# A change to a kernel

A Trainium2 kernel in raw Bass. Each change is traced through the code before it is run; then its result is given, and at the end why.

## The inputs

From the reference program:

~~~python
kernel_name = 'mk_decoder_preln_d2_seqx_r8_e7a213'
~~~

The reference program's inputs, by name, type and shape:

~~~text
x: float32 [2, 512, 128]
ctx_1024: float32 [2, 77, 128]
mask_BxSxS2_bk1: bool [2, 512, 77]
mask_Bx1x1xS2_if1: int32 [2, 1, 1, 77]
L0_attn_W_in: float32 [384, 128]
L0_attn_W_out: float32 [128, 128]
L0_attn_W_g1: float32 [128, 128]
L0_attn_W_g2: float32 [128, 128]
L0_attn_ln_w: float32 [128]
L0_xattn_Wq: float32 [128, 128]
L0_xattn_bq: float32 [128]
L0_xattn_Wk: float32 [128, 128]
L0_xattn_bk: float32 [128]
L0_xattn_Wv: float32 [128, 128]
L0_xattn_bv: float32 [128]
L0_xattn_Wo: float32 [128, 128]
L0_xattn_bo: float32 [128]
L0_ffn_Wr: float32 [128, 8]
L0_ffn_br: float32 [8]
L0_ffn_W1: float32 [8, 128, 256]
L0_ffn_W3: float32 [8, 128, 256]
L0_ffn_W2: float32 [8, 256, 128]
L1_attn_Wq: float32 [128, 128]
L1_attn_bq: float32 [128]
L1_attn_Wk: float32 [128, 128]
L1_attn_bk: float32 [128]
L1_attn_Wv: float32 [128, 128]
L1_attn_bv: float32 [128]
L1_xattn_Wq: float32 [128, 128]
L1_xattn_bq: float32 [128]
L1_xattn_Wk: float32 [128, 128]
L1_xattn_bk: float32 [128]
L1_xattn_Wv: float32 [128, 128]
L1_xattn_bv: float32 [128]
L1_xattn_Wo: float32 [128, 128]
L1_xattn_bo: float32 [128]
L1_ffn_Wr: float32 [128, 8]
L1_ffn_W1: float32 [8, 128, 512]
L1_ffn_b1: float32 [8, 512]
L1_ffn_W2: float32 [8, 512, 128]
L1_ffn_b2: float32 [8, 128]
~~~

## The kernel

This version passes the check below. Parts that the changes do not touch are left out, as marked.

~~~python
from collections import namedtuple
from contextlib import ExitStack
import numpy as np
import concourse.bass as bass
from concourse import mybir
ALU = mybir.AluOpType
# ... lines 7 to 12 stand in the diff
U8 = mybir.dt.uint8
B, S, D = 2, 512, 128
P = 128
TPB = S // P
NT = B * TPB
KEYS, H, HD = 77, 16, 8
HK = H * KEYS
NCH = -(-HK // P)
LASTR = HK - (NCH - 1) * P
NHC = 3
E0, I0 = 8, 256
C0 = I0 // P
E1, I1 = 8, 512
C1 = I1 // P
CAP = int(S / E1 * 1.25)
# ... lines 28 to 35 stand in the diff
LN_X, LN_GLA, LN_X0, LN_F0, LN_ATT, LN_X1, LN_F1 = range(7)
LN_AT = {kb: n for n, kb in enumerate([
    (LN_X, 0), (LN_X, 1), (LN_GLA, 0), (LN_GLA, 1), (LN_X0, 0), (LN_X0, 1), (LN_F0, 0), (LN_F0, 1),
    (LN_ATT, 0), (LN_X1, 0), (LN_ATT, 1), (LN_X1, 1), (LN_F1, 0), (LN_F1, 1)])}
# ... lines 40 to 45 stand in the diff
A_COLS = (S, S, 2 * P)
A_PLACE = {0: (0, 0), 1: (1, 0), 3: (1, 3 * P), 2: (2, 0)}
A_BANK = ((5, 5, 5, 5, 5, 5, 5), (5, 3, 4, 5, 6, 3, 5))
def columns(*parts):
    at, out = 0, {}
    for name, n in parts:
        out[name] = (at, n)
        at += n
    return out, at
EARLY, EARLY_N = columns(("win", 3 * D), ("wg1", D), ("wg2", D), ("wout", D), ("lnw", 1), ("ident", P))
GLA_MASK_N = LEVELS * P
WORK, WORK_N = columns(
    ("wv0", D), ("wv1", D), ("wk0", D), ("wk1", D), ("ctx0", 3 * KEYS), ("ctx1", 3 * KEYS),
    ("wq0", D), ("wo0", D), ("wq1", D), ("wo1", D), ("aq", D), ("ak", D), ("av", D),
    ("wr0", E0), ("wr1", E1),
# ... lines 61 to 69 stand in the diff
        def sb(name, shape, dt=F32):
            return ctx.enter_context(nc.sbuf_tensor(name, shape, dt))
        X = sb("X", [P, NT, D])
        N = sb("N", [P, NT, D])
# ... lines 74 to 76 left out
        half_sb = sb("half_sb", [P, HALF_N], mybir.dt.uint16)
        ffn1_sb = sb("ffn1_sb", [P, E1, 2, I1])
# ... lines 79 to 83 left out
        def wk(name, lo=0, n=None):
            at, size = WORK[name]
            return work_sb[:, at + lo:at + (size if n is None else lo + n)]
        def ea(name, lo=0, n=None):
            at, size = EARLY[name]
            return early_sb[:, at + lo:at + (size if n is None else lo + n)]
# ... lines 90 to 96 stand in the diff
        dpT = region_a[0:CAP, 0:B * E1 * S].rearrange("p (b e t) -> p b e t", b=B, e=E1)
# ... lines 98 to 119 stand in the diff
        heads = sb("heads", [P, H, HD])
        headsT = sb("headsT", [P, P])
        logits = sb("logits", [P, NT, E0])
# ... lines 123 to 128 left out
        selh = sb("selh", [P, NT, E1], BF16)
        slot = sb("slot", [P, NT, E1])
        late = 8 * NT * P
        gact = region_a[:, late:late + 2 * S].rearrange("p (i t) -> p i t", i=2)
        hid = region_a[:, late + 2 * S:late + 2 * S + 2 * C0 * S].rearrange("p (i c t) -> p i c t", i=2, c=C0)
        akT = region_a[:, 0:NT * P]
        aqT = region_a[:, 2 * NT * P:3 * NT * P]
        av_sb = region_a[:, NT * P:2 * NT * P].rearrange("p (j d) -> p j d", j=NT)
        expo = region_a[:, 3 * NT * P:3 * NT * P + B * 3 * S].rearrange("p (b k t) -> p b k t", b=B, k=3)
        amax = sb("amax", [P, B, 4])
        gmax = sb("gmax", [P, B])
        nmax = sb("nmax", [P, B])
# ... lines 141 to 157 stand in the diff
        a_q a_k a_qk a_v av_ready a_score a_raw a_pmax a_max a_gmax a_nmax a_exp a_sum a_gsum a_rtot a_pv x_att
        b_shift b_exp b_sum b_rec b_prob selp selh pos slot disp wdisp xd xd_ready dpT dpT_ready
        h_mm h_ready y_mm y_ready comb final""".split()
# ... lines 161 to 163 left out
        seq = lambda t, b: t[:, b * S:(b + 1) * S]
        ident = ea("ident")
        def total(level, b):
            if level == 0:
                return seq(decay, b)
# ... lines 169 to 174 stand in the diff
            sp.dma_start(early_sb[:, :], early).then_inc(s.early_in, 16)
            sp.dma_start(X[:, TPB:NT, :], x[1].rearrange("(j p) d -> p j d", p=P)).then_inc(s.x_in1, 16)
            sp.dma_start(glam[:, 0:GLA_MASK_N], glamask).then_inc(s.glam_in, 16)
            sp.dma_start(work_sb[:, :], work).then_inc(s.work_in, 16)
            sp.wait_ge(s.work_in, 16)
# ... lines 180 to 185 stand in the diff
                             X[:, b * TPB:(b + 1) * TPB, :]).then_inc(s.out_done, 16)
            sp.wait_ge(s.out_done, 16 * B)
        @block.gpsimd
        def _(pool):
            pool.dma_start(half_sb[:, :], half).then_inc(s.half_in, 16)
            pool.dma_start(padmask_sb[:, :], padmask).then_inc(s.masks_in, 16)
            pool.dma_start(keymask_sb[:, :], keymask).then_inc(s.masks_in, 16)
            pool.dma_start(keyrows_sb[:, :, :], keyrows).then_inc(s.masks_in, 16)
            pool.memset(A, 0.0).then_inc(s.A_zero, 1)
            for lv in range(1, LEVELS):
                for b in range(B):
# ... lines 197 to 202 left out
                    pool.tensor_tensor(total(lv, b), t[:, :, 0], t[:, :, 1], ALU.mult).then_inc(s.tot_step, 1)
                    pool.wait_ge(s.level_mm, B * lv + b + 1)
                    seg = 1 << (lv - 1)
# ... lines 206 to 220 stand in the diff
                bo = wk("bo1" if l else "bo0").rearrange("p (one d) -> p one d", one=1).broadcast_to([P, TPB, D])
                pool.tensor_tensor(xs, xs, bo, ALU.add).then_inc(s.x_bias, 1)
            def attention(b):
# ... lines 224 to 226 left out
                pool.partition_all_reduce(gsum[:, b:b + 1], asum[:, b, 3:4], P, bass.bass_isa.ReduceOp.add).then_inc(s.a_gsum, 1)
# ... lines 228 to 233 left out
            for j in range(NT):
                pool.wait_ge(s.disp, j + 1)
                if j == 0:
                    pool.wait_ge(s.pT, 3 * 2 * NT)
                pool.tensor_tensor(
                    wdisp[:, j, :, :], disp[:, j, :, :],
                    coef[:, j, :].rearrange("p (e one) -> p e one", one=1).broadcast_to([P, E1, CAP]),
                    ALU.mult).then_inc(s.wdisp, 1)
        @block.scalar
        def _(act):
            def ln_rstd(k, b):
# ... lines 245 to 248 left out
                act.activation(logvar[:, :], moments[:, :, 1], ACT.Ln, bias=tiny[:, 0:1]).then_inc(s.logvar, 1)
                act.wait_ge(s.logvar, i + 1)
                act.activation(rstd[:, :], logvar[:, :], ACT.Exp, scale=-0.5).then_inc(s.rstd, 1)
            def ln_out(k, b, scale=1.0):
                act.wait_ge(s.turned, LN_AT[k, b] + 1)
                act.activation(seq(nT, b), bank[7][:, :], ACT.Copy, scale=scale).then_inc(s.nT, 1)
            act.wait_ge(s.setup, 1)
# ... lines 256 to 259 left out
            for b in range(B):
                act.wait_ge(s.p_lg, b + 1)
                act.activation(seq(decay, b), bank[1][:, :], ACT.Sigmoid).then_inc(s.f_ready, 1)
                act.activation(seq(ks, b), bank[1][:, :], ACT.Sigmoid, scale=-1.0).then_inc(s.k_ready, 1)
                act.wait_ge(s.p_q, b + 1)
                act.activation(seq(sig, b), bank[0][:, :], ACT.Sigmoid).then_inc(s.sigq, 1)
                act.wait_ge(s.p_g1, b + 1)
                act.copy(seq(g1T, b), bank[2][:, :]).then_inc(s.g1_ready, 1)
                act.wait_ge(s.p_v, b + 1)
                act.copy(seq(v, b), bank[3][:, :]).then_inc(s.v_ready, 1)
                act.wait_ge(s.p_gate, b + 1)
# ... lines 271 to 278 stand in the diff
                act.wait_ge(s.khat_T, b + 1)
                act.copy(seq(khat, b)[:, 0:3 * P], bank[2 * b][:, 0:3 * P]).then_inc(s.khat_ready, 1)
            for b in range(B):
                ln_rstd(LN_GLA, b)
# ... lines 283 to 289 stand in the diff
                    act.activation(seq(aqT, b), bank[A_BANK[b][0]][:, :], ACT.Identity, bias=wk("abq")).then_inc(s.a_q, 1)
                elif part == 1:
                    act.wait_ge(s.a_qk, 2 * b + 2)
                    act.activation(seq(akT, b), bank[A_BANK[b][1]][:, :], ACT.Identity, bias=wk("abk")).then_inc(s.a_k, 1)
                elif part < 5:
                    k = part - 2
                    act.wait_ge(s.a_score, 3 * b + k + 1)
                    act.copy(expo[:, b, k, 0:A_COLS[k]], bank[A_BANK[b][3 + k]][:, 0:A_COLS[k]]).then_inc(s.a_raw, 1)
                else:
# ... lines 299 to 301 left out
                    for k, n in enumerate(A_COLS):
                        act.activation(expo[:, b, k, 0:n], expo[:, b, k, 0:n], ACT.Exp, bias=nmax[:, b:b + 1],
# ... lines 304 to 308 left out
            def cross(l):
                for i in range(NT + 2):
# ... lines 311 to 324 left out
                    for k in range(3):
                        if k == 2 and i >= 2:
                            g = l * NT + i - 2
                            act.wait_ge(s.hT, g + 1)
                            act.activation(headsT[:, :], bank[7][:, 0:P], ACT.Identity, bias=wk(f"bv{l}")).then_inc(s.hT_ready, 1)
                        if 1 <= i <= NT:
                            g = l * NT + i - 1
                            if g and k == 0:
                                act.wait_ge(s.pv, g)
                            act.wait_ge(s.pT, 3 * g + k + 1)
                            pt = bank[3 + (3 * g + k) % 2]
                            if k < 2:
                                act.copy(ptT[:, 4 * k:4 * k + 4, :].rearrange("p c q -> p (c q)"), pt[:, :]).then_inc(s.pT_ready, 1)
                            else:
                                act.copy(ptT[:, 8, :], pt[:, 0:P])
                                act.copy(ptT[0:LASTR, 9, :], pt[0:LASTR, P:2 * P]).then_inc(s.pT_ready, 1)
                    if i < NT:
                        g = l * NT + i
                        act.wait_ge(s.probs_ready, 3 * g + 3)
                        act.activation(probs[:, g % 2, :], probs[:, g % 2, :], ACT.Exp, scale=XSCALE).then_inc(s.exp_ready, 1)
# ... lines 345 to 409 left out
            def dispatched(b):
                for hf_ in range(2):
                    act.wait_ge(s.xd, 2 * b + hf_ + 1)
                    act.copy(xd[:, 4 * hf_:4 * hf_ + 4, b, :],
                             bank[hf_][:, 0:4 * CAP].rearrange("p (e c) -> p e c", e=4)).then_inc(s.xd_ready, 1)
# ... lines 415 to 419 left out
            for n in range(E1 * B):
                e, b = n // B, n % B
                act.wait_ge(s.dpT, n + 1)
                act.copy(dpT[:, b, e, :], bank[b][0:CAP, :]).then_inc(s.dpT_ready, 1)
        @block.vector
        def _(dve):
# ... lines 426 to 448 left out
            dve.memset(tiny[:, :], EPS).then_inc(s.setup, 1)
# ... lines 450 to 453 left out
            for b in range(B):
                dve.wait_ge(s.sigq, b + 1)
                dve.tensor_tensor(seq(qp, b), bank[0][:, :], seq(sig, b), ALU.mult).then_inc(s.q_ready, 1)
            dve.wait_ge(s.glam_in, 16)
            dve.wait_ge(s.A_zero, 1)
            for lv in range(LEVELS):
                for b in range(B):
                    i = B * lv + b
                    dve.wait_ge(s.level_mm, i + 1)
                    if lv == 0:
                        dve.wait_ge(s.f_ready, b + 1)
                        dve.tensor_tensor(seq(qp, b), seq(qp, b), seq(decay, b), ALU.mult).then_inc(s.qp_step, 1)
                    else:
# ... lines 467 to 473 left out
                        dve.tensor_tensor(qv, qv, left, ALU.mult).then_inc(s.qp_step, 1)
# ... lines 475 to 480 left out
            for c in range(3):
                for b in range(B):
                    dve.wait_ge(s.upd, 3 * (b + 1))
# ... lines 484 to 486 left out
                    else:
# ... lines 488 to 490 left out
                        dve.scalar_tensor_tensor(out=state[:, b, c, :], in0=state[:, b, c - 1, :],
                                                 scalar=total(LEVELS - 1, b)[:, c:c + 1], in1=u,
                                                 op0=ALU.mult, op1=ALU.add).then_inc(s.state_ready, 1)
# ... lines 494 to 500 stand in the diff
                dve.tensor_tensor(
                    rowm1[:, b, :].rearrange("p (c h) -> p c h", c=NCH),
# ... lines 503 to 511 stand in the diff
                dve.wait_ge(s.gate_ready, b + 1)
                dve.tensor_tensor(seq(og, b), bank[5 + b][:, :], seq(gate, b), ALU.mult).then_inc(s.og_ready, 1)
                dve.wait_ge(s.og_ready, b + 1)
                ln(LN_GLA, b, ogv)
            dve.wait_ge(s.rowm, 1 + B)
            for b in range(B):
                dve.wait_ge(s.vrep, b + 1)
                for l in range(2):
                    m = wk("rowmask") if l == 0 else rowm1[:, b, :]
                    m = m.rearrange("p (n one) -> p n one", one=1)
                    pv = bank[VREP_BANK[b]][:, 0:NCH * 2 * NHC * HD].rearrange("p (c l n) -> p c l n", c=NCH, l=2)[:, :, l, :]
                    dve.tensor_tensor(
                        vblk[:, l, b, :, 0:HD].rearrange("p (c h) f -> p c h f", c=NCH),
                        pv.rearrange("p c (h f) -> p c h f", h=NHC),
                        m.broadcast_to([P, NCH * NHC, HD]).rearrange("p (c h) f -> p c h f", c=NCH), ALU.mult)
                    dve.tensor_copy(vblk[:, l, b, :, HD:HD + 1], m).then_inc(s.vb_ready, 1)
                if b == 0:
                    add_gla = lambda b: dve.tensor_tensor(
                        X[:, b * TPB:(b + 1) * TPB, :].rearrange("p j d -> p (j d)"),
                        X[:, b * TPB:(b + 1) * TPB, :].rearrange("p j d -> p (j d)"), bank[2 * b][:, :], ALU.add)
                    dve.wait_ge(s.p_out, 1)
                    add_gla(0).then_inc(s.x_gla, 1)
                    dve.wait_ge(s.x_gla, 1)
                    ln_moments(LN_X0, 0, X)
# ... lines 536 to 541 stand in the diff
                dve.wait_ge(s.r_mm, n + 1)
                lg = bank[5][:, 0:TPB * E0].rearrange("p (j e) -> p j e", j=TPB)
                if k == 0:
                    dve.tensor_tensor(logits[:, tb, :], lg, wk("br0").rearrange("p (one e) -> p one e", one=1).broadcast_to([P, TPB, E0]),
                                      ALU.add).then_inc(s.logit, 1)
# ... lines 547 to 553 left out
                if k == 0:
                    dve.tensor_tensor(two[:, 0, tb], top[:, tb, 1], top[:, tb, 0], ALU.subtract).then_inc(s.diff, 1)
                else:
                    dve.tensor_tensor(coef[:, tb, :], logits[:, tb, :], top[:, tb, 0:1].broadcast_to([P, TPB, E1]),
                                      ALU.subtract).then_inc(s.b_shift, 1)
# ... lines 559 to 569 left out
            def softmax_two(b):
                tb = slice(b * TPB, (b + 1) * TPB)
                dve.wait_ge(s.ediff, b + 1)
                dve.tensor_scalar(two[:, 2, tb], two[:, 1, tb], 1.0, None, ALU.add).then_inc(s.one, 1)
                dve.wait_ge(s.one, b + 1)
                dve.reciprocal(two[:, 0, tb], two[:, 2, tb]).then_inc(s.w1, 1)
                dve.wait_ge(s.w1, b + 1)
                dve.tensor_tensor(two[:, 2, tb], two[:, 0, tb], two[:, 1, tb], ALU.mult).then_inc(s.w2, 1)
# ... lines 578 to 583 left out
                dve.tensor_tensor(coef[:, tb, :], sel[:, 0, tb, :], sel[:, 1, tb, :], ALU.add).then_inc(s.coef, 1)
            def chosen(b):
                tb = slice(b * TPB, (b + 1) * TPB)
                dve.tensor_tensor(selh[:, tb, :], sel[:, 0, tb, :], sel[:, 1, tb, :], ALU.add).then_inc(s.selh, 1)
            def softmax_all(b):
                tb = slice(b * TPB, (b + 1) * TPB)
                dve.wait_ge(s.b_exp, b + 1)
                dve.tensor_reduce(two[:, 0, tb], coef[:, tb, :], AX.X, ALU.add).then_inc(s.b_sum, 1)
# ... lines 592 to 594 left out
                dve.tensor_tensor(coef[:, tb, :], coef[:, tb, :], two[:, 1, tb].rearrange("p (j one) -> p j one", one=1).broadcast_to([P, TPB, E1]),
                                  ALU.mult).then_inc(s.b_prob, 1)
# ... lines 597 to 599 left out
                dve.scalar_tensor_tensor(out=slot[:, tb, :], in0=selh[:, tb, :], scalar=-BIG,
                                         in1=bank[5][:, 0:TPB * E1].rearrange("p (j e) -> p j e", j=TPB),
                                         op0=ALU.mult, op1=ALU.add).then_inc(s.slot, 1)
                dve.wait_ge(s.slot, b + 1)
                for j in range(b * TPB, (b + 1) * TPB):
                    dve.tensor_tensor(disp[:, j, :, :],
                                      wk("slots").rearrange("p (one c) -> p one c", one=1).broadcast_to([P, E1, CAP]),
                                      slot[:, j, :].rearrange("p (e one) -> p e one", one=1).broadcast_to([P, E1, CAP]),
                                      ALU.is_equal).then_inc(s.disp, 1)
            def attention(b, part):
                if part == 0:
                    dve.wait_ge(s.a_v, b + 1)
                    dve.tensor_tensor(av_sb[:, b * TPB:(b + 1) * TPB, :], bank[A_BANK[b][2]][:, :].rearrange("p (j d) -> p j d", j=TPB),
                                      wk("abv").rearrange("p (one d) -> p one d", one=1).broadcast_to([P, TPB, D]),
                                      ALU.add).then_inc(s.av_ready, 1)
# ... lines 615 to 620 left out
                elif part == 2:
                    dve.wait_ge(s.a_exp, 3 * b + 3)
                    dve.tensor_reduce(asum[:, b, 3:4], asum[:, b, 0:3], AX.X, ALU.add).then_inc(s.a_sum, 1)
                else:
# ... lines 625 to 629 left out
                    dve.scalar_tensor_tensor(out=xs, in0=bank[A_BANK[b][6]][:, :], scalar=rtot[:, b:b + 1], in1=xs,
                                             op0=ALU.mult, op1=ALU.add).then_inc(s.x_att, 1)
            def cross(l):
                for i in range(NT + 2):
                    if l == 1 and i == NT + 1:
                        softmax_all(0)
                    if i < NT:
                        g = l * NT + i
                        if g >= 2:
# ... lines 639 to 651 stand in the diff
                        pvv = bank[6][:, 0:H * (HD + 1)].rearrange("p (h f) -> p h f", h=H)
                        if g:
                            dve.wait_ge(s.heads_r, g)
                        dve.reciprocal(rsum[:, :], pvv[:, :, HD]).then_inc(s.rsum_r, 1)
                        dve.wait_ge(s.rsum_r, g + 1)
                        if g:
                            dve.wait_ge(s.hT, g)
                        dve.tensor_tensor(heads[:, :, :], pvv[:, :, 0:HD],
                                          rsum[:, :].rearrange("p (h one) -> p h one", one=1).broadcast_to([P, H, HD]),
                                          ALU.mult).then_inc(s.heads_r, 1)
                    if i >= 2:
# ... lines 663 to 665 left out
                        dve.tensor_tensor(X[:, i - 2, :], X[:, i - 2, :], bank[7][:, P:2 * P], ALU.add).then_inc(s.x_res, 1)
# ... lines 667 to 679 left out
                    else:
# ... lines 681 to 683 left out
                        if i == 1:
                            attention(1, 2)
                        if i == 2:
                            attention(1, 3)
                            dve.wait_ge(s.x_att, B)
                            ln(LN_X1, 1, X)
                        if i == 5:
                            dve.wait_ge(s.x_res, NT + TPB)
                            ln_moments(LN_F1, 0, X)
                        if i == 6:
                            ln_norm(LN_F1, 0, X)
# ... lines 695 to 702 left out
            for i in range(len(UNITS) + 1):
                if i < len(UNITS):
                    for c in range(C0):
# ... lines 706 to 709 left out
                        dve.tensor_tensor(hid[:, i % 2, c, :], bank[2 * (u % 2) + 1][:, :], gact[:, u % 2, :], ALU.mult).then_inc(s.hid, 1)
# ... lines 711 to 733 left out
                if i == E0 + 5:
                    attention(0, 2)
                    attention(0, 3)
                    dve.wait_ge(s.x_att, 1)
# ... lines 738 to 743 stand in the diff
            dve.wait_ge(s.x_res, 2 * NT)
            ln(LN_F1, 1, X)
# ... lines 746 to 748 left out
            for e in range(E1 + 1):
                if e < E1:
                    for c in range(C1):
                        q = e * C1 + c
# ... lines 753 to 755 left out
                        last = dve.tensor_scalar(h1[:, e % 2, c, :], bank[2 + c // 2][:, (c % 2) * B * CAP:(c % 2 + 1) * B * CAP],
# ... lines 757 to 759 left out
                if e >= 1:
                    for b in range(B):
# ... lines 762 to 765 left out
                        dve.tensor_tensor(y1[:, (e - 1) % 2, b, :], bank[4 + b][0:CAP, 0:D],
                                          wk("b2", (e - 1) * D, D)[0:CAP, :], ALU.add).then_inc(s.y_ready, 1)
            for b in range(B):
                dve.wait_ge(s.comb, E1 + b)
                xs = X[:, b * TPB:(b + 1) * TPB, :].rearrange("p j d -> p (j d)")
                dve.tensor_tensor(xs, xs, bank[6 + b][:, :], ALU.add).then_inc(s.final, 1)
        @block.tensor
        def _(pe):
            def mm(o, l, r, start=True, stop=True, **kw):
                return pe.matmul(o, lhsT=l, rhs=r, start=start, stop=stop, **kw)
# ... lines 776 to 789 left out
            for b in range(B):
# ... lines 791 to 793 left out
                mm(bank[1][:, :], ea("win", 2 * D, D), seq(nT, b)).then_inc(s.p_lg, 1)
                if b:
                    pe.wait_ge(s.q_ready, b)
                mm(bank[0][:, :], ea("win", D, D), seq(nT, b)).then_inc(s.p_q, 1)
                if b:
                    pe.wait_ge(s.g1_ready, b)
                mm(bank[2][:, :], ea("wg1"), seq(nT, b)).then_inc(s.p_g1, 1)
# ... lines 801 to 813 left out
            for lv in range(LEVELS):
                for b in range(B):
# ... lines 816 to 826 left out
                    for j in range(TPB):
                        t = b * TPB + j
                        last = mm(bank[LEVEL_BANK[lv % 2][b]][:, j * P:(j + 1) * P], tile(ks, t), tile(qp, t))
                    last.then_inc(s.level_mm, 1)
                both = work_sb[:, WORK["ctx0"][0]:WORK["ctx0"][0] + 6 * KEYS].rearrange("p (b n) -> p b n", b=B)
                if lv == 0:
# ... lines 833 to 839 stand in the diff
                    pe.wait_ge(s.v_ready, B)
                    pe.wait_ge(s.k_ready, B)
                    wv = work_sb[:, WORK["wv0"][0]:WORK["wv0"][0] + 2 * D].rearrange("p (l d) -> p l d", l=2)
                    for c in range(NCH):
                        n = 2 * NHC * HD
                        last = mm(bank[VREP_BANK[b]][:, c * n:(c + 1) * n].rearrange("p (l f) -> p l f", l=2),
                                  both[:, b, P * c % KEYS:P * c % KEYS + P], wv[:, :, HLO[c] * HD:(HLO[c] + NHC) * HD])
                    last.then_inc(s.vrep, 1)
            pe.wait_ge(s.q_ready, B)
            pe.wait_ge(s.kT_ready, 1)
# ... lines 850 to 854 left out
            for b in range(B):
                pe.wait_ge(s.khat_ready, b + 1)
                for c in range(3):
                    mm(bank[2 * b][:, c * P:(c + 1) * P], tile(khat, b * TPB + c), tile(v, b * TPB + c)).then_inc(s.upd, 1)
# ... lines 859 to 876 left out
            def query(l, b):
                turned(LN_X1 if l else LN_X0, b)
                mm(bank[5][:, :], wk(f"wq{l}"), seq(nT, b)).then_inc(s.q_mm, 1)
# ... lines 880 to 884 left out
            def attention(b, part):
                o = bank[A_BANK[b][part]]
                if part == 0:
                    turned(LN_ATT, b)
                    mm(o[:, :], wk("aq"), seq(nT, b)).then_inc(s.a_qk, 1)
                elif part == 1:
                    if b == 0:
                        pe.wait_ge(s.a_q, b + 1)
                    mm(o[:, :], wk("ak"), seq(nT, b)).then_inc(s.a_qk, 1)
# ... lines 894 to 899 left out
                elif part < 6:
# ... lines 901 to 907 left out
                    for kt in A_TILES[k]:
                        at, n, q0 = A_PLACE[kt][1], S - kt * P, b * S + kt * P
# ... lines 910 to 915 left out
                else:
                    pe.wait_ge(s.a_exp, 3 * b + 3)
                    pe.wait_ge(s.av_ready, b + 1)
                    for j in range(TPB):
                        for kt in range(j + 1):
                            k, at = A_PLACE[kt]
                            c = at + (j - kt) * P
                            last = mm(o[:, j * P:(j + 1) * P], expo[:, b, k, c:c + P], av_sb[:, b * TPB + kt, :],
                                      start=(kt == 0), stop=(kt == j))
                    last.then_inc(s.a_pv, 1)
            def cross(l):
                for i in range(NT + 2):
# ... lines 928 to 943 stand in the diff
                            ln(LN_X0, 1, done)
                        if i == 3:
# ... lines 946 to 950 left out
                    else:
                        if i == 0:
                            ln(LN_ATT, 1)
                            for part in range(6):
                                attention(1, part)
# ... lines 956 to 966 left out
                    for k in range(3):
                        if k == 2 and i >= 2:
                            g = l * NT + i - 2
                            pe.wait_ge(s.heads_r, g + 1)
# ... lines 971 to 973 left out
                            pe.transpose(bank[7][:, 0:P], heads[:, :, :].rearrange("p h f -> p (h f)"), ident).then_inc(s.hT, 1)
                        if 1 <= i <= NT:
                            g, b = l * NT + i - 1, (i - 1) // TPB
                            if k == 0:
                                pe.wait_ge(s.exp_ready, g + 1)
                            n = 3 * g + k
                            if n >= 2:
                                pe.wait_ge(s.pT_ready, n - 1)
                            for c in range(4 * k, min(4 * k + 4, NCH)):
                                rows = P if c < NCH - 1 else LASTR
                                last = pe.transpose(bank[3 + n % 2][0:rows, (c % 4) * P:(c % 4 + 1) * P],
                                                    probs[:, g % 2, c * P:c * P + rows], ident)
                            last.then_inc(s.pT, 1)
                    if 1 <= i <= NT:
                        g, b = l * NT + i - 1, (i - 1) // TPB
                        if g:
                            pe.wait_ge(s.heads_r, g)
                        for c in range(NCH):
                            if c % 4 == 0:
                                pe.wait_ge(s.pT_ready, 3 * g + c // 4 + 1)
                            rows = P if c < NCH - 1 else LASTR
                            lo = HLO[c] * (HD + 1)
# ... lines 996 to 998 left out
                        last.then_inc(s.pv, 1)
                    if i >= 2:
                        g = l * NT + i - 2
                        pe.wait_ge(s.hT_ready, g + 1)
                        mm(bank[7][:, P:2 * P], headsT[:, :], wk(f"wo{l}")).then_inc(s.wo, 1)
# ... lines 1004 to 1008 left out
            def positions(b):
                pe.wait_ge(s.selh, b + 1)
                for j in range(TPB):
                    for i in range(j + 1):
                        last = mm(bank[5][:, j * E1:(j + 1) * E1], hf("below") if i == j else hf("ones"), selh[:, b * TPB + i, :],
                                  start=(i == 0), stop=(i == j))
                last.then_inc(s.pos, 1)
            pe.wait_ge(s.x_gla, 1)
            ln(LN_X0, 0)
# ... lines 1018 to 1024 stand in the diff
            for i in range(len(UNITS) + 1):
                if i < len(UNITS):
                    b, e = UNITS[i]
                    for c in range(C0):
# ... lines 1029 to 1031 left out
                        for m in range(2):
                            last = mm(bank[2 * (u % 2) + m][:, :], ffn0_sb[:, e, m, c * P:(c + 1) * P], seq(nT, b))
# ... lines 1034 to 1071 left out
            def dispatch(b):
                pe.wait_ge(s.disp, (b + 1) * TPB)
                for half_ in range(2):
# ... lines 1075 to 1080 left out
                    last.then_inc(s.xd, 1)
# ... lines 1082 to 1089 left out
            for e in range(E1 + 2):
# ... lines 1091 to 1116 left out
                if e >= 2:
                    for b in range(B):
                        pe.wait_ge(s.y_ready, B * (e - 2) + b + 1)
                        pe.wait_ge(s.dpT_ready, B * (e - 2) + b + 1)
                        for j in range(TPB):
                            last = mm(bank[6 + b][:, j * P:(j + 1) * P], dpT[:, b, e - 2, j * P:(j + 1) * P], y1[:, (e - 2) % 2, b, :],
                                      start=(e == 2 and j == 0), stop=(e == E1 + 1), skip_group_check=True)
                        if b == B - 1 or e == E1 + 1:
                            last.then_inc(s.comb, 1)
def constants():
    r = np.arange(P)
    levels = np.zeros((P, LEVELS, P), np.float32)
    levels[r, 0, r] = 1.0
    for lv in range(1, LEVELS):
# ... lines 1131 to 1137 stand in the diff
            rows[:, c, k] = (P * c + r) // KEYS == HLO[c] + k
    both = lambda n, base=0.0: np.broadcast_to(np.arange(n, dtype=np.float32) + np.float32(base), (P, n))
    half = np.zeros((P, HALF_N), np.float32)
    def put(name, a):
        at, n = HALF[name]
        half[:a.shape[0], at:at + n] = a
    put("ident", np.eye(P))
# ... lines 1145 to 1151 stand in the diff
    from concourse.bass_utils import run_bass_kernel_spmd
    a = {k: np.asarray(v) for k, v in a.items()}
    levels, head, rows, both, half = constants()
    row = lambda v: np.broadcast_to(v.reshape(1, -1), (P, v.size))
    col = lambda v: v.reshape(P, 1)
    def pack(index, total, values):
        out = np.zeros((P, total), np.float32)
        for name, (at, n) in index.items():
            out[:, at:at + n] = values[name]
        return out
    early = pack(EARLY, EARLY_N, {
        "win": a["L0_attn_W_in"].T, "wg1": a["L0_attn_W_g1"].T, "wg2": a["L0_attn_W_g2"].T,
        "wout": a["L0_attn_W_out"].T, "lnw": col(a["L0_attn_ln_w"]), "ident": np.eye(P, dtype=np.float32)})
    ctxT = [np.tile(a["ctx_1024"][b].T, (1, 3)) for b in range(B)]
    work = pack(WORK, WORK_N, {
        "wv0": a["L0_xattn_Wv"], "wv1": a["L1_xattn_Wv"].T, "wk0": a["L0_xattn_Wk"], "wk1": a["L1_xattn_Wk"].T,
        "ctx0": ctxT[0], "ctx1": ctxT[1],
        "wq0": a["L0_xattn_Wq"], "wo0": a["L0_xattn_Wo"], "wq1": a["L1_xattn_Wq"].T, "wo1": a["L1_xattn_Wo"].T,
        "aq": a["L1_attn_Wq"], "ak": a["L1_attn_Wk"], "av": a["L1_attn_Wv"],
        "wr0": a["L0_ffn_Wr"], "wr1": a["L1_ffn_Wr"],
        "bq0": col(a["L0_xattn_bq"]), "bk0": col(a["L0_xattn_bk"]), "bv0": col(a["L0_xattn_bv"]),
        "bq1": col(a["L1_xattn_bq"]), "bk1": col(a["L1_xattn_bk"]), "bv1": col(a["L1_xattn_bv"]),
        "abq": col(a["L1_attn_bq"]), "abk": col(a["L1_attn_bk"]),
# ... lines 1175 to 1181 stand in the diff
    padmask = a["mask_BxSxS2_bk1"].transpose(2, 0, 1).reshape(KEYS, B * S).copy().view(np.uint32)
    key = a["mask_Bx1x1xS2_if1"].reshape(B, KEYS)
# ... lines 1184 to 1190 stand in the diff
    out = nc.dram_tensor("out", (B, S, D), F32, kind="ExternalOutput").ap()
    program(nc, *args, out)
    r = run_bass_kernel_spmd(nc, [{f"in_{n}": v for n, v in arrays.items()}], core_ids=[0])
    return r.results[0]["out"]
~~~

## The check

Each version is built for the chip and then run in the instruction-level simulator with its race detector on. The run must end, and the outputs must be finite and agree with the reference within bounds. A version can fail by a data race, a semaphore race, a deadlock, NaN or inf, wrong values, a read of memory that it has not written, or a refusal by the build. The simulator fills memory that was never written with NaN and refuses most reads of bytes that still belong to an earlier tile.

## Change 1, to the kernel above

~~~diff
--- before.py
+++ after.py
@@ -7,6 +7,7 @@
 ACT = mybir.ActivationFunctionType
 AX = mybir.AxisListType
 F32 = mybir.dt.float32
+F32R = mybir.dt.float32r
 BF16 = mybir.dt.bfloat16
 U32 = mybir.dt.uint32
 I32 = mybir.dt.int32
@@ -28,8 +29,12 @@
 LEVELS = 8
 EPS = 1e-5
 BIG = 1024.0
-HEADS_OF_BANK = (6, 6, 4)
-HEAD_BASE = (0, 6, 12)
+HEADS_OF_BANK = (5, 5, 6)
+HEAD_BASE = (0, 5, 10)
+PK = KEYS + 1
+GH = 5
+GROUPS = [(g * GH * HD, min(GH * HD, D - g * GH * HD)) for g in range(-(-H // GH))]
+Q_PARTS, K_PARTS = ("hi", "hi", "lo"), ("hi", "lo", "hi")
 HLO = [min(P * c // KEYS, H - NHC) for c in range(NCH)]
 XSCALE = float(HD) ** -0.5
 ASCALE = float(D) ** -0.5
@@ -40,6 +45,7 @@
 LN_BEFORE = [[LN_AT[LN_X0, 1] + 1 + (i > 6) for i in range(NT + 2)],
              [LN_AT[LN_ATT, 1] + 1 + (i > 2) + (i > 6) for i in range(NT + 2)]]
 UNITS = [(b, e) for b in range(B) for e in range(E0)]
+QUERY_REST = (3, 4)
 LEVEL_BANK = ((5, 6), (7, 4))
 VREP_BANK = (3, 1)
 A_TILES = ((0,), (1, 3), (2,))
@@ -61,9 +67,9 @@
     ("bq0", 1), ("bk0", 1), ("bv0", 1), ("bq1", 1), ("bk1", 1), ("bv1", 1), ("abq", 1), ("abk", 1),
     ("b1", E1 * C1),
     ("bo0", D), ("bo1", D), ("abv", D), ("br0", E0), ("b2", E1 * D),
-    ("headmask", H), ("rowmask", NCH * NHC), ("slots", CAP), ("experts", E0),
+    ("stackmask", GH), ("rowmask", NCH * NHC), ("slots", CAP), ("experts", E0),
 )
-HALF, HALF_N = columns(("ident", P), ("below", P), ("ones", P), ("future", P), ("maskout", HK))
+HALF, HALF_N = columns(("ident", P), ("below", P), ("ones", P), ("future", P), ("maskout", H * PK))
 def program(nc, x, early, glamask, work, half, padmask, keymask, keyrows, ffn0, ffn1, out):
     ctx = ExitStack()
     with ctx:
@@ -90,7 +96,10 @@
         def hf(name, rows=P):
             at, size = HALF[name]
             return half_sb[0:rows, at:at + size].bitcast(BF16)
-        region_a = sb("region_a", [P, 11 * NT * P + 3 * B * D])
+        def arena(name, cols):
+            offset = -(-nc.sbuf_base // 32) * 32
+            return sb(name, [P, cols]), offset
+        region_a, offset_a = arena("region_a", 11 * NT * P + 3 * B * D)
         gla = [region_a[:, i * NT * P:(i + 1) * NT * P] for i in range(11)]
         decay, qp, ks, sig, A, v, gate, khat, g1T, og, glam = gla
         state = region_a[:, 11 * NT * P:].rearrange("p (b c e) -> p b c e", b=B, c=3)
@@ -98,22 +107,21 @@
         region_b = sb("region_b", [P, E0 * 3 * I0])
         ffn0_sb = region_b[:, :].rearrange("p (e m i) -> p e m i", e=E0, m=3)
         disp = region_b[:, 0:NT * E1 * CAP].rearrange("p (j e c) -> p j e c", j=NT, e=E1)
-        region_c = sb("region_c", [P, 6 * HK])
-        kblk = region_c[:, 0:4 * HK].rearrange("p (l b n) -> p l b n", l=2, b=B)
-        probs = region_c[:, 4 * HK:].rearrange("p (i n) -> p i n", i=2)
+        region_c, offset_c = arena("region_c", 4 * H * PK + 2 * HK)
+        kblk = nc.alloc_sbuf_tensor_at("kblk", [P, 2, B, H * PK], F32R, offset=offset_c)
+        probs = region_c[:, 4 * H * PK:].rearrange("p (i n) -> p i n", i=2)
         wdisp = region_c[:, 0:NT * E1 * CAP].rearrange("p (j e c) -> p j e c", j=NT, e=E1)
         totals = sb("totals", [P, 2 * NT * P])
         vblk = sb("vblk", [P, 2, B, NCH * NHC, HD + 1])
         rowm1 = sb("rowm1", [P, B, NCH * NHC])
         keep1 = sb("keep1", [P, B, NCH])
         keyrows_sb = sb("keyrows_sb", [P, B, NCH], I32)
-        keymask_sb = sb("keymask_sb", [KEYS, B], I32)
+        keymask_sb = sb("keymask_sb", [1, B * PK], I32)
         padmask_sb = sb("padmask_sb", [KEYS, NT * P // 4], U32)
         maskT0 = sb("maskT0", [KEYS, NT * P], BF16)
-        maskT1 = sb("maskT1", [KEYS, B, P], BF16)
-        keyoff = sb("keyoff", [KEYS, B])
-        kT = sb("kT", [P, 2, B, KEYS])
-        qT = sb("qT", [P, NT * P])
+        kT = sb("kT", [P, 2 * B * PK])
+        qhi = sb("qhi", [P, S], F32R)
+        qlo = sb("qlo", [P, S], F32R)
         ptT = sb("ptT", [P, NCH, P])
         rowmax = sb("rowmax", [P, H])
         rsum = sb("rsum", [P, H])
@@ -141,17 +149,27 @@
         asum = sb("asum", [P, B, 4])
         gsum = sb("gsum", [P, B])
         rtot = sb("rtot", [P, B])
-        xd = sb("xd", [P, E1, B, CAP])
-        h1 = sb("h1", [P, 2, C1, B * CAP])
-        y1 = sb("y1", [CAP, 2, B, D])
+        nx, nh = E1 * B * CAP, 2 * C1 * B * CAP
+        region_d, offset_d = arena("region_d", nx + nh + 2 * B * D)
+        xd = region_d[:, 0:nx].rearrange("p (e b c) -> p e b c", e=E1, b=B)
+        h1 = region_d[:, nx:nx + nh].rearrange("p (i c n) -> p i c n", i=2, c=C1)
+        y1 = region_d[0:CAP, nx + nh:].rearrange("p (i b d) -> p i b d", i=2, b=B)
+        nk = 2 * B * PK
+        khi = nc.alloc_sbuf_tensor_at("khi", [P, nk], F32R, offset=offset_d)
+        klo = nc.alloc_sbuf_tensor_at("klo", [P, nk], F32R, offset=offset_d + 4 * nk)
+        kstack = nc.alloc_sbuf_tensor_at("kstack", [P, len(GROUPS), nk], F32R, offset=offset_d + 8 * nk)
+        maskrow = nc.alloc_sbuf_tensor_at("maskrow", [1, B * PK], F32R, offset=offset_d + 24 * nk)
+        onesrow = nc.alloc_sbuf_tensor_at("onesrow", [1, S], F32R, offset=offset_d + 28 * nk)
+        qstack = [nc.alloc_sbuf_tensor_at(f"qstack{b}", [P, len(GROUPS), S], F32R,
+                                          offset=offset_a + 4 * (6 * NT * P + b * len(GROUPS) * S)) for b in range(B)]
         bank = [ctx.enter_context(nc.psum_tensor(f"bank{i}", [P, 512], F32)) for i in range(8)]
         names = """early_in glam_in work_in half_in masks_in ffn0_in ffn1_in out_done
         x_in0 x_in1 stats moments logvar rstd normed turned nT
         p_lg p_q p_g1 p_v p_gate f_ready k_ready sigq q_ready g1_ready v_ready gate_ready
         A_zero level_mm level_kept qp_step ks_step tot_step khat_T khat_ready upd state_ready
         o_ready og_ready x_gla p_out
-        kT_mm kT_ready vrep vb_ready kblk_ready setup keyoff rowm maskT
-        q_mm qT_ready score score_free rmax probs_ready exp_ready pT pT_ready pv heads_r rsum_r hT hT_ready
+        kT_mm kT_ready vrep vb_ready kblk_ready setup maskrow onesrow rowm maskT
+        k_split k_stacked q_mm q_hi q_lo q_stacked score score_free rmax probs_ready exp_ready pT pT_ready pv heads_r rsum_r hT hT_ready
         wo x_bias x_res
         r_mm logit top topi topf diff ediff one w1 w2 eq1 coef_p coef
         gu act hid down x_ffn act_free
@@ -169,6 +187,8 @@
             at = sum(NT * P >> i for i in range(1, level))
             n = S >> level
             return totals[:, at + b * n:at + (b + 1) * n]
+        def stacked(n):
+            return 16 * len(GROUPS) * (3 * n + max(n - B, 0))
         @block.sync
         def _(sp):
             sp.dma_start(X[:, 0:TPB, :], x[0].rearrange("(j p) d -> p j d", p=P)).then_inc(s.x_in0, 16)
@@ -180,6 +200,24 @@
             sp.dma_start(ffn0_sb[:, :, :, :], ffn0.rearrange("p (e m i) -> p e m i", e=E0, m=3)).then_inc(s.ffn0_in, 16)
             sp.wait_ge(s.ffn0_in, 16)
             sp.dma_start(ffn1_sb[:, :, :, :], ffn1.rearrange("p (e m i) -> p e m i", e=E1, m=2)).then_inc(s.ffn1_in, 16)
+            sp.wait_ge(s.k_split, 2)
+            sp.wait_ge(s.maskrow, 1)
+            for g, (f0, n) in enumerate(GROUPS):
+                for p, part in enumerate(K_PARTS):
+                    sp.dma_start(kstack[p * n:(p + 1) * n, g, :].bitcast(F32), (khi if part == "hi" else klo)[f0:f0 + n, :].bitcast(F32)).then_inc(s.k_stacked, 16)
+                sp.dma_start(kstack[3 * n:3 * n + 1, g, nk // 2:].bitcast(F32), maskrow[:, :].bitcast(F32)).then_inc(s.k_stacked, 16)
+            for l in range(2):
+                for b in range(B):
+                    sp.wait_ge(s.q_lo, 2 * l + b + 1)
+                    if l == 0 and b == 0:
+                        sp.wait_ge(s.og_ready, B)
+                        sp.wait_ge(s.upd, 3 * B)
+                    for g, (f0, n) in enumerate(GROUPS):
+                        for p, part in enumerate(Q_PARTS):
+                            sp.dma_start(qstack[b][p * n:(p + 1) * n, g, :].bitcast(F32),
+                                         (qhi if part == "hi" else qlo)[f0:f0 + n, :].bitcast(F32)).then_inc(s.q_stacked, 16)
+                        if l == 1:
+                            sp.dma_start(qstack[b][3 * n:3 * n + 1, g, :].bitcast(F32), onesrow[:, :].bitcast(F32)).then_inc(s.q_stacked, 16)
             for b in range(B):
                 sp.wait_ge(s.final, b + 1)
                 sp.dma_start(out[b].rearrange("(j p) d -> p j d", p=P),
@@ -206,15 +244,26 @@
                     kv = seq(ks, b).rearrange("p (n two g) -> p n two g", two=2, g=seg)[:, :, 0, :]
                     right = t[:, :, 1].rearrange("p (n one) -> p n one", one=1).broadcast_to([P, S // (2 * seg), seg])
                     pool.tensor_tensor(kv, kv, right, ALU.mult).then_inc(s.ks_step, 1)
+            pool.memset(onesrow[:, :], 1.0).then_inc(s.onesrow, 1)
+            pool.wait_ge(s.kT_ready, 1)
+            pool.tensor_copy(khi[:, :], kT[:, :]).then_inc(s.k_split, 1)
+            pool.wait_ge(s.k_split, 1)
+            pool.tensor_tensor(klo[:, :], kT[:, :], khi[:, :], ALU.subtract).then_inc(s.k_split, 1)
+            pool.wait_ge(s.work_in, 16)
+            pool.wait_ge(s.k_stacked, 16 * 4 * len(GROUPS))
+            full = len(GROUPS) - 1
             for l in range(2):
+                rows = 3 * GH * HD + l
+                last_rows = 3 * GROUPS[-1][1] + l
                 for b in range(B):
-                    pool.wait_ge(s.kT_ready, 1)
-                    pool.wait_ge(s.work_in, 16)
-                    pool.tensor_tensor(
-                        kblk[:, l, b, :].rearrange("p (h k) -> p h k", h=H),
-                        kT[:, l, b, :].rearrange("p (one k) -> p one k", one=1).broadcast_to([P, H, KEYS]),
-                        wk("headmask").rearrange("p (h one) -> p h one", one=1).broadcast_to([P, H, KEYS]),
-                        ALU.mult).then_inc(s.kblk_ready, 1)
+                    at = (l * B + b) * PK
+                    for g in range(full):
+                        pool.tensor_tensor(
+                            kblk[0:rows, l, b, g * GH * PK:(g + 1) * GH * PK].rearrange("p (h k) -> p h k", h=GH),
+                            kstack[0:rows, g, at:at + PK].rearrange("p (one k) -> p one k", one=1).broadcast_to([rows, GH, PK]),
+                            wk("stackmask")[0:rows, :].rearrange("p (h one) -> p h one", one=1).broadcast_to([rows, GH, PK]), ALU.mult)
+                    pool.tensor_copy(kblk[0:last_rows, l, b, full * GH * PK:],
+                                     kstack[0:last_rows, full, at:at + PK]).then_inc(s.kblk_ready, 1)
             def add_bias(l, b):
                 pool.wait_ge(s.normed, LN_AT[LN_X1 if l else LN_X0, b] + 1)
                 xs = X[:, b * TPB:(b + 1) * TPB, :]
@@ -271,8 +320,8 @@
                 act.activation(seq(gate, b), bank[4][:, :], ACT.Sigmoid).then_inc(s.gate_ready, 1)
             act.wait_ge(s.kT_mm, 1)
             for l in range(2):
-                last = act.activation(kT[:, l, :, :], bank[2][:, l * B * KEYS:(l + 1) * B * KEYS].rearrange("p (b k) -> p b k", b=B),
-                                      ACT.Identity, bias=wk(f"bk{l}"))
+                cols = slice(l * B * PK, (l + 1) * B * PK)
+                last = act.activation(kT[:, cols], bank[2][:, cols], ACT.Identity, bias=wk(f"bk{l}"))
             last.then_inc(s.kT_ready, 1)
             act.preload_act_table_set("natural_log_exp_and_others")
             for b in range(B):
@@ -283,7 +332,9 @@
                 ln_out(LN_GLA, b, scale=ea("lnw"))
             def query(l, b):
                 act.wait_ge(s.q_mm, 2 * l + b + 1)
-                act.activation(seq(qT, b), bank[5][:, :], ACT.Identity, bias=wk(f"bq{l}")).then_inc(s.qT_ready, 1)
+                if 2 * l + b:
+                    act.wait_ge(s.q_stacked, stacked(2 * l + b))
+                act.activation(qhi[:, :], bank[5][:, :], ACT.Identity, bias=wk(f"bq{l}")).then_inc(s.q_hi, 1)
             def attention(b, part):
                 if part == 0:
                     act.wait_ge(s.a_qk, 2 * b + 1)
@@ -494,7 +545,7 @@
             dve.wait_ge(s.work_in, 16)
             dve.wait_ge(s.masks_in, 48)
             dve.tensor_scalar(keep1[:, :, :], keyrows_sb[:, :, :], 0.0, None, ALU.not_equal).then_inc(s.rowm, 1)
-            dve.tensor_scalar(keyoff[:, :], keymask_sb[:, :], 0.0, None, ALU.is_equal).then_inc(s.keyoff, 1)
+            dve.tensor_scalar(maskrow[:, :], keymask_sb[:, :], 0.0, -1e18, ALU.is_equal, ALU.mult).then_inc(s.maskrow, 1)
             dve.tensor_copy(maskT0[:, :], padmask_sb[:, :].bitcast(U8)).then_inc(s.maskT, 1)
             dve.wait_ge(s.rowm, 1)
             for b in range(B):
@@ -503,9 +554,6 @@
                     wk("rowmask").rearrange("p (c h) -> p c h", c=NCH),
                     keep1[:, b, :].rearrange("p (c one) -> p c one", one=1).broadcast_to([P, NCH, NHC]),
                     ALU.mult).then_inc(s.rowm, 1)
-            dve.wait_ge(s.keyoff, 1)
-            for b in range(B):
-                dve.tensor_copy(maskT1[:, b, :], keyoff[:, b:b + 1].broadcast_to([KEYS, P])).then_inc(s.maskT, 1)
             ogv = og.rearrange("p (j d) -> p j d", j=NT)
             for b in range(B):
                 dve.wait_ge(s.o_ready, b + 1)
@@ -536,6 +584,11 @@
             ln_norm(LN_X0, 0, X)
             dve.wait_ge(s.p_out, 2)
             add_gla(1).then_inc(s.x_gla, 1)
+            def query_rest(l, b):
+                dve.wait_ge(s.q_hi, 2 * l + b + 1)
+                dve.scalar_tensor_tensor(out=qlo[:, :], in0=bank[5][:, :], scalar=wk(f"bq{l}"), in1=qhi[:, :],
+                                         op0=ALU.add, op1=ALU.subtract).then_inc(s.q_lo, 1)
+            query_rest(0, 0)
             def router(k, b):
                 n = B * k + b
                 tb = slice(b * TPB, (b + 1) * TPB)
@@ -639,13 +692,15 @@
                             dve.wait_ge(s.pT, 3 * (g - 1))
                         for k, (n, h0) in enumerate(zip(HEADS_OF_BANK, HEAD_BASE)):
                             dve.wait_ge(s.score, 3 * g + k + 1)
-                            sc = bank[k][:, 0:n * KEYS].rearrange("p (h k) -> p h k", h=n)
+                            sc = bank[k][:, 0:n * PK].rearrange("p (h k) -> p h k", h=n)[:, :, 0:KEYS]
                             dve.tensor_reduce(rowmax[:, h0:h0 + n], sc, AX.X, ALU.max).then_inc(s.rmax, 1)
                             dve.wait_ge(s.rmax, 3 * g + k + 1)
                             dve.tensor_tensor(
                                 probs[:, g % 2, h0 * KEYS:(h0 + n) * KEYS].rearrange("p (h k) -> p h k", h=n), sc,
                                 rowmax[:, h0:h0 + n].rearrange("p (h one) -> p h one", one=1).broadcast_to([P, n, KEYS]),
                                 ALU.subtract).then_inc(s.probs_ready, 1)
+                    if i == QUERY_REST[l]:
+                        query_rest(l, 1)
                     if 1 <= i <= NT:
                         g = l * NT + i - 1
                         dve.wait_ge(s.pv, g + 1)
@@ -738,6 +793,8 @@
                     ln_moments(LN_X1, 0, X)
                 if i == E0 + 5:
                     ln_norm(LN_X1, 0, X)
+                if i == E0 + 7:
+                    query_rest(1, 0)
             dve.wait_ge(s.x_ffn, len(UNITS))
             ln(LN_ATT, 1, X)
             cross(1)
@@ -833,7 +890,7 @@
                     pe.wait_ge(s.work_in, 16)
                     pe.wait_ge(s.g1_ready, B)
                     for l in range(2):
-                        last = mm(bank[2][:, l * B * KEYS:(l + 1) * B * KEYS].rearrange("p (b k) -> p b k", b=B), wk(f"wk{l}"), both[:, :, 0:KEYS])
+                        last = mm(bank[2][:, l * B * PK:(l + 1) * B * PK].rearrange("p (b k) -> p b k", b=B), wk(f"wk{l}"), both[:, :, 0:PK])
                     last.then_inc(s.kT_mm, 1)
                 if 1 <= lv <= 2:
                     b = lv - 1
@@ -928,16 +985,21 @@
                     if i < NT:
                         g, b = l * NT + i, i // TPB
                         if i % TPB == 0:
-                            pe.wait_ge(s.qT_ready, 2 * l + b + 1)
+                            pe.wait_ge(s.q_stacked, stacked(2 * l + b + 1))
                             pe.wait_ge(s.kblk_ready, 2 * l + b + 1)
                         for k, (n, h0) in enumerate(zip(HEADS_OF_BANK, HEAD_BASE)):
                             if g:
                                 pe.wait_ge(s.probs_ready, 3 * (g - 1) + k + 1)
-                            o = bank[k][:, 0:n * KEYS]
-                            cols = slice(h0 * KEYS, (h0 + n) * KEYS)
-                            mm(o, tile(qT, i), kblk[:, l, b, cols], stop=False)
-                            mT = tile(maskT0, i) if l == 0 else maskT1[:, b, :]
-                            mm(o, mT, hf("maskout", KEYS)[:, cols], start=False).then_inc(s.score, 1)
+                            at = 0
+                            for gr in ((k,) if k < 2 else (2, 3)):
+                                rows, m = 3 * GROUPS[gr][1] + l, GROUPS[gr][1] // HD * PK
+                                last = mm(bank[k][:, at:at + m], qstack[b][0:rows, gr, (i % TPB) * P:(i % TPB + 1) * P],
+                                          kblk[0:rows, l, b, h0 * PK + at:h0 * PK + at + m], stop=(l == 1))
+                                at += m
+                            if l == 0:
+                                last = mm(bank[k][:, 0:n * PK], tile(maskT0, i), hf("maskout", KEYS)[:, h0 * PK:(h0 + n) * PK],
+                                          start=False, skip_group_check=True)
+                            last.then_inc(s.score, 1)
                     done = l * NT + max(i - 2, 0)
                     if l == 0:
                         if i == 2:
@@ -1018,7 +1080,7 @@
             query(0, 0)
             pe.wait_ge(s.x_gla, B)
             pe.wait_ge(s.half_in, 16)
-            pe.wait_ge(s.maskT, 3)
+            pe.wait_ge(s.maskT, 1)
             pe.wait_ge(s.vb_ready, 2 * B)
             cross(0)
             pe.wait_ge(s.ffn0_in, 16)
@@ -1131,7 +1193,8 @@
         seg = 1 << (lv - 1)
         key, query = r[:, None] // seg, r[None, :] // seg
         levels[:, lv, :] = (query == key + 1) & (key % 2 == 0)
-    head = (np.arange(P)[:, None] // HD == np.arange(H)[None, :]).astype(np.float32)
+    head = np.ones((P, GH), np.float32)
+    head[0:3 * GH * HD] = (r[0:3 * GH * HD, None] % (GH * HD)) // HD == np.arange(GH)[None, :]
     rows = np.zeros((P, NCH, NHC), np.float32)
     for c in range(NCH):
         for k in range(NHC):
@@ -1145,7 +1208,7 @@
     put("below", r[:, None] < r[None, :])
     put("ones", np.ones((P, P)))
     put("future", np.where(r[None, :] < r[:, None], -1e30, 0.0))
-    put("maskout", np.tile(-1e18 * np.eye(KEYS), (1, H)))
+    put("maskout", np.tile(-1e18 * np.eye(KEYS, PK), (1, H)))
     return levels.reshape(P, -1), head, rows.reshape(P, -1), both, (half.view(np.uint32) >> 16).astype(np.uint16)
 def kernel(**a):
     import concourse.bacc as bacc
@@ -1175,7 +1238,7 @@
         "b1": a["L1_ffn_b1"].reshape(E1 * C1, P).T,
         "bo0": row(a["L0_xattn_bo"]), "bo1": row(a["L1_xattn_bo"]), "abv": row(a["L1_attn_bv"]),
         "br0": row(a["L0_ffn_br"]), "b2": row(a["L1_ffn_b2"]),
-        "headmask": head, "rowmask": rows, "slots": both(CAP, -BIG), "experts": both(E0)})
+        "stackmask": head, "rowmask": rows, "slots": both(CAP, -BIG), "experts": both(E0)})
     chunks = lambda w, n: w.reshape(w.shape[0], n, P, D).transpose(2, 0, 1, 3).reshape(P, w.shape[0], n * D)
     ffn0 = np.stack([a["L0_ffn_W1"].transpose(1, 0, 2), a["L0_ffn_W3"].transpose(1, 0, 2), chunks(a["L0_ffn_W2"], C0)], 2)
     ffn1 = np.stack([a["L1_ffn_W1"].transpose(1, 0, 2), chunks(a["L1_ffn_W2"], C1)], 2)
@@ -1184,7 +1247,7 @@
     keyrows = key[:, np.arange(NCH * P) % KEYS].reshape(B, NCH, P).transpose(2, 0, 1)
     arrays = {
         "x": a["x"], "early": early, "glamask": levels, "work": work, "half": half, "padmask": padmask,
-        "keymask": key.T, "keyrows": keyrows, "ffn0": ffn0.reshape(P, -1), "ffn1": ffn1.reshape(P, -1)}
+        "keymask": key[:, np.arange(PK) % KEYS].reshape(1, B * PK), "keyrows": keyrows, "ffn0": ffn0.reshape(P, -1), "ffn1": ffn1.reshape(P, -1)}
     arrays = {k: np.ascontiguousarray(v) for k, v in arrays.items()}
     nc = bacc.Bacc("TRN2", target_bir_lowering=False, num_devices=1)
     args = [nc.dram_tensor(f"in_{n}", v.shape, mybir.dt.from_np(v.dtype), kind="ExternalInput").ap() for n, v in arrays.items()]
~~~

### Trace

1. The hunks, in order.
 - Constants: `F32R`; `HEADS_OF_BANK` (5, 5, 6), `HEAD_BASE` (0, 5, 10); `PK` = 78; four `GROUPS` (0,40), (40,40), (80,40), (120,8); `QUERY_REST = (3, 4)`; `stackmask`; wider `maskout`.
 - Buffers: `kblk` as F32R over `region_c`; `khi`, `klo`, `kstack`, `maskrow`, `onesrow` over `region_d`; `qstack` over `region_a`; new `qhi`, `qlo`; `qT`, `maskT1`, `keyoff` removed.
 - Semaphores: `maskrow`, `onesrow`, `k_split`, `k_stacked`, `q_hi`, `q_lo`, `q_stacked` replace `keyoff`, `qT_ready`.
 - sync: stacking DMAs. gpsimd: key split and `kblk`. scalar: `kT` columns and `qhi`. vector: `maskrow`, `query_rest`, score views of 78 columns.
 - tensor: `kT` with 78 columns, grouped score matmuls in banks 0 to 2, `maskT` wait of 1. Host: `stackmask`, `maskout`, `keymask`.

2. Do the overlays in `region_d` fit? CAP is 80, so `nx` = 8·2·80 = 1280, `nh` = 2·4·160 = 1280, and the rest is 512: 3072 columns, 12288 bytes. `nk` = 312. `kstack` runs from byte 2496 to 7488, `maskrow` from 7488 to 8112, and `onesrow` from 8736 to 10784. They are disjoint and inside the region.

3. Does `qstack` land on live data? `qstack[0]` takes `region_a` columns 6144 to 8192 (`gate`, `khat`), and `qstack[1]` takes 8192 to 10240 (`g1T`, `og`). The first DMA follows `sp.wait_ge(s.og_ready, B)` and `sp.wait_ge(s.upd, 3 * B)`, which end the reads of `gate` and of `khat`. `expo` ends at 3072 + 3072 = 6144, exactly below. `gact` and `hid` (8192 to 11264) do share columns with `qstack[1]`, but the layer-0 units start on PE after `cross(0)`, and the second write of `qstack[1]` needs the fourth `q_lo`, after vector's `dve.wait_ge(s.x_ffn, len(UNITS))`.

4. The key path. `kT` columns are (l, b, k), 4·78 = 312, and `both[:, :, 0:PK]` lies inside 3·77 columns. sync waits `k_split` 2 and `maskrow` 1, then issues 4·(3+1) = 16 DMAs, 256 increments. gpsimd waits 16·4·4 = 256, the full sum, so all have landed. Layer 0 reads rows 0:120 and 0:24. Layer 1 reads rows 0:121 and 0:25, the extra row being written for columns 156 onward, which are exactly layer 1. `stackmask` row 120 is one. No unwritten row is read.

5. `s.onesrow` is waited on by nobody. Its memset is on partition 0, and `khi`, later on the same queue, covers that partition too. The Trainium skill, "GPSIMD Engine Reference", says a Q7 core starts instruction N+1 when its own share of N is done. The same core therefore writes `onesrow` before its share of `khi`, and sync reads `onesrow` only after `k_split` reached 2. This closes.

6. Counts of `q_stacked`. Layer 0 issues 4·3 = 12 DMAs per batch (192), layer 1 issues 4·4 = 16 (256). Running sums are 192, 384, 640, 896. `stacked(1..4)` gives 64·3, 64·6, 64·10, 64·14: the same numbers. A batch is not issued before its `q_lo`, and `qhi` of a later batch waits for the earlier total, so partial counts cannot stand in for it.

7. Layer-0 scores in bank 2, k = 2. The loop `for gr in ((k,) if k < 2 else (2, 3))` issues two matmuls, columns 0:390 and 390:468, both with the default `start=True`. Then the mask matmul covers 0:468 with `start=False, skip_group_check=True`. Are the bits of columns 0:390 still set? The Trainium skill, "PSUM — Partial Sum Buffer", states that a `first_mm` matmul clears the bits of the whole 2 KiB bank in its quadrants, and that a later matmul without it overwrites where the bit is clear. Group 3 clears group 2's bits, so the mask overwrites the scores of heads 10 to 14. They become 0 or -1e18: finite and wrong. Layer 1 has no mask matmul, so it is not affected. On the chip this fault shows only when outputs are compared.

8. Does the query hand-off progress in layer 0? `query_rest(0, 0)` runs on vector before `cross(0)`, and PE at i = 0 waits `stacked(1)` = 192. For batch 1, vector calls `query_rest(0, 1)` at i = 3, after the scores of i = 3. PE issues those scores without needing `q_lo` 2, because `i % TPB == 0` is false at 3. PE at i = 4 waits 384, which the call at i = 3 feeds through sync. The scalar lines that call `query` are left out, so their place is not judged. On the printed lines layer 0 has no cycle.

9. Layer 1, batch 0. `query_rest(1, 0)` sits at unit trip `E0 + 7` = 15, of `len(UNITS) + 1` = 17 trips, so it is reached. PE at i = 0 waits 640, fed by the third `q_lo`.

10. Layer 1, batch 1. Which trip publishes the fourth `q_lo`? Vector has `if i == QUERY_REST[l]: query_rest(l, 1)`, and `QUERY_REST[1]` is 4. That block stands after the `if i < NT:` score block of the same trip.
 - At i = 4, g = 8 + 4 = 12, and vector first executes `dve.wait_ge(s.score, 3 * g + k + 1)` with k = 0: it needs 37.
 - PE has given 3·12 = 36 after trip 3. At i = 4, `i % TPB == 0` holds and b = 1, so it executes `pe.wait_ge(s.q_stacked, stacked(2 * l + b + 1))` = `stacked(4)` = 896 before any score matmul.
 - `q_stacked` stands at 640. The last 16 DMAs follow `sp.wait_ge(s.q_lo, 2 * l + b + 1)` = 4 on sync.
 - `q_lo` is 3: the calls made so far are (0,0), (0,1) and (1,0). The fourth is behind vector's wait for score 37.

11. Can anything break that ring? `q_lo` is incremented only in `query_rest`, a name this change introduces, and the diff has just three call sites. `score` is incremented only by `last.then_inc(s.score, 1)`, after the PE wait. Each engine's stream waits in program order, so neither side can pass. The ring is vector (score 37), PE (`q_stacked` 896), sync (`q_lo` 4), vector. Layer 0 escaped because its index is 3, one trip before the boundary at 4.

12. Remaining places. The vector operation for `qlo` has one PSUM input, bank 5, and one SBUF tensor, `qhi`, which is legal. It is ordered after scalar's read of bank 5 by `q_hi`. Groups are at most 468 fp32 columns, inside a bank. `maskT` now gets one increment and PE waits for 1.

13. Weighing. The bit clearing in step 7 would give wrong layer-0 scores, but the outputs must exist before they can be compared. The cycle in step 10 occurs on every schedule and keeps `cross(1)` from passing i = 4, so the run cannot end. The forecast is a deadlock, with the wrong layer-0 values hidden behind it.

Verdict before the run: it deadlocks (chance of passing: 2 in 100).

### Result

The version was refused by the build.

~~~text
AssertionError: memset: ap has dtype dt.float32r, which MEMSET cannot write (the compiler back end fails NEFF generation with NCC_IXCG864, an ISA check); memset a float32 bitcast of the access pattern instead, ap.bitcast(dt.float32), which fills it with the constant's float32 bits (a float32r matmul truncates the low 12 mantissa bits of whatever the tile holds)
  line 1255, in kernel: program(nc, *args, out)
  line 226, in program: @block.gpsimd
  line 247, in _: pool.memset(onesrow[:, :], 1.0).then_inc(s.onesrow, 1)
~~~

## Trying a fix

The build refuses a MEMSET whose output access pattern has dtype float32r. The message points at line 247, `pool.memset(onesrow[:, :], 1.0).then_inc(s.onesrow, 1)`. The change adds that line, and it also allocates `onesrow` as `[1, S]` in `F32R`, so the slice carries the refused dtype. The refusal comes while the program is built, before any wait is run. A repair can write the same float32 bits of 1.0 through a float32 view. Bitcasting at the memset is the right place: the allocation stays as it is, and the DMA that reads the row already uses `onesrow[:, :].bitcast(F32)`. The other printed memsets write `A`, a slice of the float32 `region_a`, and `tiny`, whose allocation is not printed but which this change leaves alone. `onesrow` is the only printed memset of an `F32R` tensor.

~~~diff
--- before.py
+++ after.py
@@ -245,5 +245,5 @@
                     right = t[:, :, 1].rearrange("p (n one) -> p n one", one=1).broadcast_to([P, S // (2 * seg), seg])
                     pool.tensor_tensor(kv, kv, right, ALU.mult).then_inc(s.ks_step, 1)
-            pool.memset(onesrow[:, :], 1.0).then_inc(s.onesrow, 1)
+            pool.memset(onesrow[:, :].bitcast(F32), 1.0).then_inc(s.onesrow, 1)
             pool.wait_ge(s.kT_ready, 1)
             pool.tensor_copy(khi[:, :], kT[:, :]).then_inc(s.k_split, 1)
~~~

The view changes neither bytes nor counts, and 1.0 has zero low mantissa bits, so the refused memset is cured without new risk. Two faults it hid should remain: the ring of step 10, in which vector waits for score 37 and PE for `q_stacked` 896, and behind it the cleared written-bits of step 7. Neither belongs to this message. A deadlock is the likely next result. Chance of passing: 2 in 100.

The patched version stopped with an error in the simulator.

~~~text
RuntimeError: Attempt to read from psum tensor bank0 but that data is in the middle of an accumulation group. 
~~~

### A second try, on top of the first

The memset refusal is gone: its cause was right and the patch sufficed, and a fault it hid now shows. The message says a read of `bank0` met an open accumulation group. In layer 0 the score matmul runs with `stop=False`; the mask matmul, the one meant to close it, carries `skip_group_check=True` and likely leaves the tracked group open. Vector then reads the bank. The change added that flag because one mask matmul spans groups 2 and 3 in bank 2, the place where step 7 finds cleared bits. Closing each group with its own mask matmul over the same columns, before the next start, cures both. The same call order serves every bank. Step 10's ring, score 37 against `q_stacked` 896, also still stands, so `QUERY_REST[1]` becomes 3, before the boundary trip.

~~~diff
--- before.py
+++ after.py
@@ -46,5 +46,5 @@
              [LN_AT[LN_ATT, 1] + 1 + (i > 2) + (i > 6) for i in range(NT + 2)]]
 UNITS = [(b, e) for b in range(B) for e in range(E0)]
-QUERY_REST = (3, 4)
+QUERY_REST = (3, 3)
 LEVEL_BANK = ((5, 6), (7, 4))
 VREP_BANK = (3, 1)
@@ -996,8 +996,8 @@
                                 last = mm(bank[k][:, at:at + m], qstack[b][0:rows, gr, (i % TPB) * P:(i % TPB + 1) * P],
                                           kblk[0:rows, l, b, h0 * PK + at:h0 * PK + at + m], stop=(l == 1))
+                                if l == 0:
+                                    last = mm(bank[k][:, at:at + m], tile(maskT0, i),
+                                              hf("maskout", KEYS)[:, h0 * PK + at:h0 * PK + at + m], start=False)
                                 at += m
-                            if l == 0:
-                                last = mm(bank[k][:, 0:n * PK], tile(maskT0, i), hf("maskout", KEYS)[:, h0 * PK:(h0 + n) * PK],
-                                          start=False, skip_group_check=True)
                             last.then_inc(s.score, 1)
                     done = l * NT + max(i - 2, 0)
~~~

Each score group now starts, takes its mask and stops on identical columns, as before the change; the start of group 3 clears bits but keeps group 2's finished data. `score` still rises once per bank. Vector's fourth `q_lo` comes after the scores of trip 3, so `q_stacked` can reach 896 for trip 4. The left-out scalar and tensor lines likely publish that query by then. Further hidden faults in the stacking or its precision remain possible. Chance of passing: 66 in 100.

The patched version passed the check.

The build and the simulator accept the three patched places together; the patched version was not run on a chip. The patch cures the faults and keeps the stacked keys and queries. Bank 2 gives up its one long mask matmul for two, and in layer 1 vector's wait for `q_hi` moves one trip earlier. No run tested `QUERY_REST = (3, 3)` alone, and the last forecast guessed where the left-out `query` calls stand.

## Why change 1 failed

The deciding rule comes from the assertion: MEMSET cannot write an access pattern of dtype `float32r`. The version before the change defines no `F32R` and passed the build, so none of its memsets met that rule. The build stops as the instruction is emitted, before any schedule or value exists.

The message adds that a float32r matmul truncates the low 12 mantissa bits. For 1.0 those bits are zero, so the row of ones keeps its exact value.

The second run adds a rule of the simulator: data in a PSUM bank may not be read while that data is in the middle of a tracked accumulation group. The passing run fits the reading that a closing matmul under `skip_group_check=True` does not end a group opened by a checked start. Before the change, each bank's score and mask matmuls covered the same columns and neither carried that flag. This rule is the simulator's, not the chip's: the Trainium skill, "PSUM — Partial Sum Buffer", says that the mark on the last matmul of a group has no observable effect on hardware, and that a synchronised read of a partial sum is allowed. In banks 0 and 1 the patch therefore only closes the tracked group, while in bank 2 it also mends the overwritten scores of step 7, which a chip would meet.

The trace in hindsight. Step 5 went wrong by omission. It tested the memset of `onesrow` only for its order against `khi` and the sync read, and assumed that the instruction was legal. Step 12 checked operand legality for `qlo` alone.

Step 13 ranked a hang first. A refusal by the build precedes any hang, and behind it the simulator stopped at `bank0`, in a different place from the ring.

Step 7 quoted `start=False, skip_group_check=True` but asked only about the written-bits in bank 2. It did not ask whether the mask matmul closes the group that `stop=False` leaves open, a question that concerns banks 0 and 1 as well. The stop at `bank0` comes from that open group and not from the cleared bits, so it leaves what step 7 says of the bits untested.

The ring in steps 10 and 11 and the bit clearing in step 7 recount correctly, but no run reached the one or compared outputs for the other before both places were mended. The patched version still lacks a wait on `s.onesrow` and passes, which agrees with the closure in step 5.

To carry over. When a change gives a tensor the dtype `float32r`, check every instruction that writes it under that dtype, a constant-filling memset included. Do this before tracing order or values. When a matmul that should end an accumulation group gains `skip_group_check=True`, check which matmul still closes that group before the bank is read.
